# A change to a kernel

A Trainium2 kernel in raw Bass. Each change is traced through the code before it is run; then its result is given, and at the end why.

## The reference

~~~python
import numpy as np
import jax
import jax.numpy as jnp
def _softmax(x, axis=-1):
    return jax.nn.softmax(x, axis=axis)
def _gelu(x):
    return jax.nn.gelu(x, approximate=True)
def _silu(x):
    return jax.nn.silu(x)
def _sigmoid(x):
    return jax.nn.sigmoid(x)
def _layernorm(x, axis=-1, eps=1e-05):
    m = jnp.mean(x, axis=axis, keepdims=True)
    v = jnp.var(x, axis=axis, keepdims=True)
    return (x - m) / jnp.sqrt(v + eps)
def _scatter_add(tgt, idx, src, axis=0):
    return tgt.at[idx].add(src)
def _segment_sum(src, seg, n):
    return jax.ops.segment_sum(src, seg, n)
kernel_name = 'mk_rec_standalone_d1_rec_r8_07ea0b'
def setup_inputs(seed: int=0):
    np.random.seed(seed)
    _w = jnp.asarray
    def _rec_inputs():
        import jax
        import jax.numpy as jnp
        _rk = jax.random.key(seed)
        r_inputs = jax.random.uniform(jax.random.fold_in(_rk, 1), (1024, 12500), jnp.float32, 0.0, 1)
        return r_inputs
    r_inputs = _rec_inputs()
    def _L0_rec_setup():
        import jax, jax.numpy as jnp
        import numpy as np
        BATCH = 256
        BUCKETS = 12500
        DIM = 64
        key = jax.random.key(seed)
        k1, k2 = jax.random.split(key)
        inputs = jax.random.uniform(k1, (BATCH, BUCKETS), dtype=jnp.float32)
        embeddings = jax.random.normal(k2, (BUCKETS, DIM), dtype=jnp.float32)
        return {'inputs': inputs, 'embeddings': embeddings}
    _L0_rec_all = _L0_rec_setup()
    _L0_rec_in = {k: v for k, v in _L0_rec_all.items() if k in ('embeddings',)}
    del _L0_rec_all
    return {'r_inputs': r_inputs, 'L0_rec_embeddings': _L0_rec_in['embeddings']}
def reference(r_inputs, L0_rec_embeddings):
    import jax
    import jax.numpy as jnp
    def _L0_rec_ref(inputs, embeddings):
        import jax, jax.numpy as jnp
        import numpy as np
        BATCH = 256
        BUCKETS = 12500
        DIM = 64
        out = jnp.matmul(inputs, embeddings)
        s = jnp.sum(inputs, axis=-1, keepdims=True)
        out = jnp.where(s > 0, out / s, jnp.zeros_like(out))
        return out
    y = _L0_rec_ref(r_inputs, L0_rec_embeddings)
    return y
_drawn_inputs = setup_inputs
def setup_inputs(seed=0):
    import zlib
    import numpy as np
    out = dict(_drawn_inputs(seed))
    spreads = {}
    factors = {}
    for name, (base, spread) in spreads.items():
        noise = np.random.default_rng([zlib.crc32(name.encode()), seed]).standard_normal(out[name].shape)
        drawn = base * np.exp(spread * noise) if base else spread * noise
        out[name] = jnp.asarray(drawn.astype(out[name].dtype))
    for name, factor in factors.items():
        out[name] = (out[name] * factor).astype(out[name].dtype)
    return out
~~~

## The kernel

This version passes the check below.

~~~python
import concourse.bass as bass
from concourse import mybir
from contextlib import ExitStack
def rec_kernel(nc: bass.Bass, x: bass.AP, emb: bass.AP, out: bass.AP):
    fp32 = mybir.dt.float32
    bf16 = mybir.dt.bfloat16
    u32 = mybir.dt.uint32
    ALU = mybir.AluOpType
    ACT = mybir.ActivationFunctionType
    AX = mybir.AxisListType
    BATCH, BUCKETS = x.shape
    DIM = emb.shape[1]
    P = 128
    ROWS = 32
    QUARTERS = P // ROWS
    QCOLS = BUCKETS // QUARTERS
    PAIR = 2 * ROWS
    PAIRS = 7
    CHUNKS = 2 * PAIRS
    COLS = PAIRS * PAIR
    STEPS = -(-QCOLS // COLS)
    LAST = STEPS - 1
    LAST_COLS = QCOLS - LAST * COLS
    LAST_FULL = LAST_COLS // PAIR
    LAST_REST = LAST_COLS % PAIR
    TILES = 4
    GROUPS = BATCH // ROWS // TILES
    TROWS = GROUPS * ROWS
    LOOPED = 6
    SPLIT = 4
    PARTS = [(0, SPLIT), (SPLIT, PAIRS)]
    assert LOOPED == LAST and LOOPED % 2 == 0 and QCOLS * QUARTERS == BUCKETS
    x_view = x.rearrange("(g r) (i k) -> i r g k", r=ROWS, i=QUARTERS)
    def emb_rows(i, start, pairs):
        a = i * QCOLS + start
        return emb[bass.ds(a, pairs * PAIR), :].rearrange("(q r t) d -> r q (t d)", r=ROWS, t=2)
    ctx = ExitStack()
    with ctx:
        def sb(name, shape, dt=fp32):
            return ctx.enter_context(nc.sbuf_tensor(name, shape, dt))
        def ps(name):
            return ctx.enter_context(nc.psum_tensor(name, [P, 512], fp32))
        def sem(name):
            return ctx.enter_context(nc.semaphore(name))
        xt = [sb(f"x_tile{k}", [P, GROUPS, COLS]) for k in range(TILES)]
        tt = [sb(f"transposed{k}", [P, CHUNKS, TROWS]) for k in range(TILES)]
        et = [sb(f"emb{n}", [P, PAIRS, 2 * DIM]) for n in range(2)]
        e_last = sb("emb_last", [P, PAIRS, 2 * DIM])
        dump = sb("dump", [P, GROUPS, COLS], bf16)
        table_dump = sb("table_dump", [P, 1])
        partial = sb("partial_sums", [P, STEPS + 1, TILES * GROUPS])
        quarter_sums = sb("quarter_sums", [P, TILES * GROUPS])
        ident = sb("ident", [P, P])
        fold = sb("fold", [P, ROWS])
        zeros = sb("zeros", [P, TROWS], bf16)
        acc_sb = [sb(f"acc_sb{h}", [P, TROWS]) for h in range(2)]
        rowsum = sb("rowsum", [P, TILES * 2])
        inverse = sb("inverse", [P, TILES * 2])
        positive = sb("positive", [P, TILES * 2], u32)
        scaled = sb("scaled", [P, 4, 2, DIM])
        result = sb("result", [P, 4, 2, DIM])
        acc = [ps(f"acc{h}") for h in range(2)]
        sum_ps = ps("sum_ps")
        flip = [ps(f"flip{h}") for h in range(2)]
        x_landed = [[sem(f"x_landed{q}_{k}") for k in range(TILES)] for q in range(2)]
        part_landed = [[sem(f"part_landed{q}_{m}") for m in range(2)] for q in range(2)]
        e_landed = [sem(f"e_landed{n}") for n in range(2)]
        e_last_landed = sem("e_last_landed")
        tile_transposed = sem("tile_transposed")
        tile_summed = sem("tile_summed")
        half_multiplied = [sem(f"half_multiplied{h}") for h in range(2)]
        zeros_ready = sem("zeros_ready")
        pads_ready = sem("pads_ready")
        pad_cleared = sem("pad_cleared")
        ident_zeroed = sem("ident_zeroed")
        ident_ready = sem("ident_ready")
        fold_ready = sem("fold_ready")
        quarters_ready = sem("quarters_ready")
        sums_folded = sem("sums_folded")
        scale_ready = sem("scale_ready")
        sums_copied = sem("sums_copied")
        part_summed = sem("part_summed")
        acc_copied = sem("acc_copied")
        flipped = sem("flipped")
        result_zeroed = sem("result_zeroed")
        scaled_ready = sem("scaled_ready")
        result_ready = sem("result_ready")
        stored = sem("stored")
        block = ctx.enter_context(nc.Block())
        LOWER, UPPER = (1, 0), (2, 3)
        def tile_landed(eng, k, done):
            eng.wait_ge(x_landed[0][k], done)
            eng.wait_ge(x_landed[1][k], done)
        def part_in(eng, m):
            eng.wait_ge(part_landed[0][m], 64)
            eng.wait_ge(part_landed[1][m], 64)
        def held(eng, value):
            return value if isinstance(value, int) else eng.snap(value)
        def load_x(eng, quarters, k, start, cols=COLS):
            for i in quarters:
                eng.dma_start(xt[k][ROWS * i:ROWS * (i + 1), :, 0:cols],
                              x_view[i, :, GROUPS * k:GROUPS * (k + 1), bass.ds(start, cols)]
                              ).then_inc(x_landed[quarters is UPPER][k], 16)
        def part_cols(m):
            q0, q1 = PARTS[m]
            return q0 * PAIR, min(q1 * PAIR, LAST_COLS)
        def load_part(eng, quarters, m):
            c0, c1 = part_cols(m)
            for k in (2, 3):
                for i in quarters:
                    eng.dma_start(xt[k][ROWS * i:ROWS * (i + 1), :, c0:c1],
                                  x_view[i, :, GROUPS * k:GROUPS * (k + 1), LAST * COLS + c0:LAST * COLS + c1]
                                  ).then_inc(part_landed[quarters is UPPER][m], 16)
        def load_e(eng, n, start):
            for i in reversed(range(QUARTERS)):
                eng.dma_start(et[n][ROWS * i:ROWS * (i + 1), :, :],
                              emb_rows(i, start, PAIRS)).then_inc(e_landed[n], 16)
        def load_e_last(eng):
            eng.wait_ge(pads_ready, 1)
            for i in range(QUARTERS):
                p = ROWS * i
                start = LAST * COLS
                eng.dma_start(e_last[p:p + ROWS, 0:LAST_FULL, :],
                              emb_rows(i, start, LAST_FULL)).then_inc(e_last_landed, 16)
                row = i * QCOLS + start + LAST_FULL * PAIR
                both = LAST_REST // 2
                eng.dma_start(e_last[p:p + both, LAST_FULL, :],
                              emb[row:row + 2 * both, :].rearrange("(r t) d -> r (t d)", t=2)
                              ).then_inc(e_last_landed, 16)
                if LAST_REST % 2:
                    eng.dma_start(e_last[p + both:p + both + 1, LAST_FULL, 0:DIM],
                                  emb[row + 2 * both:row + 2 * both + 1, :]).then_inc(e_last_landed, 16)
        def slot_free(eng, done):
            eng.wait_ge(tile_transposed, done)
            eng.wait_ge(tile_summed, done)
        def load_last_step(eng, quarters, between=None):
            for k in range(2):
                slot_free(eng, 4 * (LAST - 1) + k + 1)
                load_x(eng, quarters, k, LAST * COLS, LAST_COLS)
            if between:
                between(eng)
            slot_free(eng, 4 * LAST)
            for m in range(2):
                load_part(eng, quarters, m)
        E_LAST = 16 * QUARTERS * (2 + LAST_REST % 2)
        @block.sync
        def _(sp):
            load_x(sp, LOWER, 0, 0)
            load_e(sp, 0, 0)
            for k in range(1, TILES):
                load_x(sp, LOWER, k, 0)
            def next_step(s, n):
                start = held(sp, (s + 1) * COLS)
                e_free = held(sp, s + 1)
                for k in range(TILES):
                    slot_free(sp, held(sp, 4 * s + k + 1))
                    load_x(sp, LOWER, k, start)
                    if k == 1:
                        sp.wait_ge(half_multiplied[1], e_free)
                        load_e(sp, 1 - n, start)
            with sp.Fori(0, LOOPED // 2 - 1, 1) as two:
                for n in range(2):
                    next_step(two * 2 + n, n)
            next_step(LAST - 2, 0)
            load_last_step(sp, LOWER, load_e_last)
            out_view = out.rearrange("(h a u p) d -> p h u a d", h=2, a=2, u=2)
            for h in range(2):
                sp.wait_ge(result_ready, h + 1)
                for u in range(2):
                    sp.dma_start(out_view[:, h, u, :, :], result[:, 2 * h + u, :, :]).then_inc(stored, 16)
            sp.wait_ge(stored, 64)
        @block.scalar
        def _(act):
            def sum_columns(k, slot, c0, c1):
                for n in range(GROUPS):
                    last = nc.scalar.activation(dump[:, n, 0:c1 - c0], xt[k][:, n, c0:c1], ACT.Copy,
                                                accum_out=partial[:, bass.ds(slot, 1), GROUPS * k + n])
                last.then_inc(tile_summed, 1)
            act.wait_ge(zeros_ready, 1)
            nc.scalar.activation(table_dump[:], zeros[:, 0:1], ACT.Copy)
            with act.Fori(0, LOOPED, 1) as s:
                landed = held(act, 32 * (s + 1))
                for k in range(TILES):
                    done = held(act, 4 * s + k + 1)
                    tile_landed(act, k, landed)
                    sum_columns(k, s, 0, COLS)
                    act.wait_ge(tile_summed, done)
            for k in range(2):
                tile_landed(act, k, 32 * STEPS)
                act.wait_ge(tile_summed, 4 * LAST + k)
                sum_columns(k, LAST, 0, LAST_COLS)
            for n, (m, k) in enumerate(((0, 2), (0, 3), (1, 2))):
                part_in(act, m)
                act.wait_ge(tile_summed, 4 * LAST + 2 + n)
                sum_columns(k, LAST + m, *part_cols(m))
        @block.gpsimd
        def _(pool):
            for k in range(TILES):
                load_x(pool, UPPER, k, 0)
            nc.gpsimd.memset(zeros[:], 0.0).then_inc(zeros_ready, 1)
            nc.gpsimd.memset(result[:], 0.0).then_inc(result_zeroed, 1)
            nc.gpsimd.memset(e_last[:, LAST_FULL, :], 0.0).then_inc(pads_ready, 1)
            nc.gpsimd.memset(ident[:], 0.0).then_inc(ident_zeroed, 1)
            pool.wait_ge(ident_zeroed, 1)
            nc.gpsimd.affine_select(out=ident[:], in_=ident[:], compare_op=ALU.not_equal, fill=1.0, base=0,
                                    pattern=[[-1, P]], channel_multiplier=1).then_inc(ident_ready, 1)
            with pool.Fori(0, LOOPED - 1, 1) as s:
                start = held(pool, (s + 1) * COLS)
                for k in range(TILES):
                    slot_free(pool, held(pool, 4 * s + k + 1))
                    load_x(pool, UPPER, k, start)
            load_last_step(pool, UPPER)
        @block.vector
        def _(dve):
            def transpose_tile(k):
                nc.vector.transpose(
                    tt[k][:].rearrange("p j (n c) -> p n j c", c=ROWS),
                    xt[k][:].rearrange("p n (q r t) -> p (n q) t r", t=2, r=ROWS)).then_inc(tile_transposed, 1)
            def clear_pad(k):
                nc.vector.memset(xt[k][:, :, LAST_COLS:COLS], 0.0).then_inc(pad_cleared, 1)
            dve.wait_ge(ident_ready, 1)
            nc.vector.tensor_reduce(fold[:], ident[:].rearrange("p (i r) -> p r i", r=ROWS),
                                    AX.X, ALU.add).then_inc(fold_ready, 1)
            with dve.Fori(0, LOOPED, 1) as s:
                landed = held(dve, 32 * (s + 1))
                free = held(dve, s + 1)
                for k in range(TILES):
                    tile_landed(dve, k, landed)
                    if k % 2 == 0:
                        dve.wait_ge(half_multiplied[k // 2], free)
                    transpose_tile(k)
            for k in range(2):
                tile_landed(dve, k, 32 * STEPS)
                clear_pad(k)
                if k == 0:
                    dve.wait_ge(half_multiplied[0], STEPS)
                dve.wait_ge(pad_cleared, k + 1)
                transpose_tile(k)
            def transpose_part(m):
                q0, q1 = PARTS[m]
                part_in(dve, m)
                if m == 0:
                    clear_pad(2)
                    clear_pad(3)
                    dve.wait_ge(half_multiplied[1], STEPS)
                    dve.wait_ge(pad_cleared, 4)
                for k in (2, 3):
                    for t in range(2):
                        last = nc.vector.transpose(
                            tt[k][:, 2 * q0 + t:2 * q1:2, :].rearrange("p q (n c) -> p n q c", c=ROWS),
                            xt[k][:, :, q0 * PAIR:q1 * PAIR].rearrange("p n (q r t) -> p t n q r",
                                                                       t=2, r=ROWS)[:, t])
                    last.then_inc(tile_transposed, 1)
            def sum_steps(h):
                g = slice(16 * h, 16 * h + 16)
                nc.vector.tensor_reduce(quarter_sums[:, g], partial[:, 0:STEPS + h, g].rearrange("p s g -> p g s"),
                                        AX.X, ALU.add).then_inc(quarters_ready, 1)
            def copy_acc(h):
                dve.wait_ge(half_multiplied[h], STEPS + 1)
                nc.vector.tensor_copy(acc_sb[h][:], acc[h][:, 0:TROWS]).then_inc(acc_copied, 1)
            def per_block(t, h):
                v = t[:, 4 * h:4 * h + 4].rearrange("p (a u) -> p u a", a=2)
                return v.unsqueeze(3).broadcast_to((P, 2, 2, DIM))
            def scales(h):
                b = slice(4 * h, 4 * h + 4)
                dve.wait_ge(sums_folded, h + 1)
                nc.vector.tensor_copy(rowsum[:, b], sum_ps[:, b]).then_inc(sums_copied, 1)
                dve.wait_ge(sums_copied, h + 1)
                nc.vector.tensor_scalar(positive[:, b], rowsum[:, b], 0.0, None, ALU.is_gt).then_inc(scale_ready, 1)
                nc.vector.reciprocal(inverse[:, b], rowsum[:, b]).then_inc(scale_ready, 1)
            def finish(h):
                blocks = slice(2 * h, 2 * h + 2)
                dve.wait_ge(scale_ready, 2 * h + 2)
                dve.wait_ge(flipped, h + 1)
                nc.vector.tensor_tensor(
                    scaled[:, blocks, :, :],
                    flip[h][:, 0:2 * P].rearrange("p (u a d) -> p u a d", u=2, a=2),
                    per_block(inverse, h), ALU.mult).then_inc(scaled_ready, 1)
                dve.wait_ge(scaled_ready, h + 1)
                if h == 0:
                    dve.wait_ge(result_zeroed, 1)
                nc.vector.copy_predicated(result[:, blocks, :, :], per_block(positive, h),
                                          scaled[:, blocks, :, :]).then_inc(result_ready, 1)
            transpose_part(0)
            copy_acc(0)
            dve.wait_ge(tile_summed, 4 * LAST + 2)
            sum_steps(0)
            transpose_part(1)
            c0, c1 = part_cols(1)
            nc.vector.tensor_reduce(partial[:, STEPS, 3 * GROUPS:4 * GROUPS], xt[3][:, :, c0:c1],
                                    AX.X, ALU.add).then_inc(part_summed, 1)
            scales(0)
            finish(0)
            dve.wait_ge(part_summed, 1)
            dve.wait_ge(tile_summed, 4 * LAST + 5)
            sum_steps(1)
            copy_acc(1)
            scales(1)
            finish(1)
        @block.tensor
        def _(pe):
            def multiply(h, e, chunks=range(CHUNKS), final=False):
                for j in chunks:
                    for a in range(2):
                        mm = nc.tensor.matmul(acc[h][64 * a:64 * a + 64, 0:TROWS],
                                              e[:, j // 2, DIM * (j % 2):DIM * (j % 2 + 1)],
                                              tt[2 * h + a][:, j, :],
                                              start=False, stop=final and j == CHUNKS - 1)
                return mm
            pe.wait_ge(zeros_ready, 1)
            for h in range(2):
                for a in range(2):
                    mm = nc.tensor.matmul(acc[h][64 * a:64 * a + 64, 0:TROWS], zeros[:, 0:DIM], zeros[:],
                                          start=True, stop=False)
                mm.then_inc(half_multiplied[h], 1)
            with pe.Fori(0, LOOPED // 2, 1) as two:
                for n in range(2):
                    pe.wait_ge(e_landed[n], 64 * two + 64)
                    for h in range(2):
                        pe.wait_ge(tile_transposed, 8 * two + (4 * n + 2 * h + 2))
                        multiply(h, et[n]).then_inc(half_multiplied[h], 1)
            def fold_sums(h):
                pe.wait_ge(quarters_ready, h + 1)
                by_part = quarter_sums[:].rearrange("p (b w) -> p w b", w=4)
                for w in range(4):
                    mm = nc.tensor.matmul(sum_ps[ROWS * w:ROWS * (w + 1), 4 * h:4 * h + 4], fold[:],
                                          by_part[:, w, 4 * h:4 * h + 4], start=True, stop=True)
                mm.then_inc(sums_folded, 1)
            def flip_half(h):
                pe.wait_ge(acc_copied, h + 1)
                for u in range(2):
                    mm = nc.tensor.transpose(flip[h][:, P * u:P * (u + 1)],
                                             acc_sb[h][:, P * u:P * (u + 1)], ident[:])
                mm.then_inc(flipped, 1)
            pe.wait_ge(e_last_landed, E_LAST)
            pe.wait_ge(tile_transposed, 4 * LAST + 2)
            multiply(0, e_last, final=True).then_inc(half_multiplied[0], 1)
            pe.wait_ge(tile_transposed, 4 * LAST + 4)
            multiply(1, e_last, range(0, 2 * SPLIT))
            pe.wait_ge(fold_ready, 1)
            fold_sums(0)
            flip_half(0)
            pe.wait_ge(tile_transposed, 4 * LAST + 6)
            multiply(1, e_last, range(2 * SPLIT, CHUNKS), final=True).then_inc(half_multiplied[1], 1)
            fold_sums(1)
            flip_half(1)
_INS = ["r_inputs", "L0_rec_embeddings"]
_OUTS = [((1024, 64), "float32")]
def kernel(**inputs):
    import numpy as _np
    import concourse.bacc as _bacc
    from concourse import mybir as _mybir
    from concourse.bass_utils import run_bass_kernel_spmd as _run
    nc = _bacc.Bacc("TRN2", target_bir_lowering=False, num_devices=1)
    arrays, args = {}, []
    for name in _INS:
        a = _np.ascontiguousarray(inputs[name])
        arrays[f"in_{name}_dram"] = a
        args.append(nc.dram_tensor(f"in_{name}_dram", a.shape, _mybir.dt.from_np(a.dtype), kind="ExternalInput").ap())
    for i, (shape, dtype) in enumerate(_OUTS):
        dt = _mybir.dt.from_np(_np.dtype(dtype))
        args.append(nc.dram_tensor(f"out_{i}_dram", shape, dt, kind="ExternalOutput").ap())
    rec_kernel(nc, *args)
    r = _run(nc, [arrays], core_ids=[0])
    got = tuple(r.results[0][f"out_{i}_dram"] for i in range(len(_OUTS)))
    return got[0]
~~~

## The check

Each version is built for the chip and then run in the instruction-level simulator with its race detector on. The run must end, and the outputs must be finite and agree with the reference within bounds. A version can fail by a data race, a semaphore race, a deadlock, NaN or inf, wrong values, a read of memory that it has not written, or a refusal by the build. The simulator fills memory that was never written with NaN and refuses most reads of bytes that still belong to an earlier tile.

## Change 1, to the kernel above

~~~diff
--- before.py
+++ after.py
@@ -27,8 +27,8 @@
     GROUPS = BATCH // ROWS // TILES
     TROWS = GROUPS * ROWS
     LOOPED = 6
-    SPLIT = 4
-    PARTS = [(0, SPLIT), (SPLIT, PAIRS)]
+    PARTS = [(0, 3), (3, 5), (5, 7)]
+    SLOTS = STEPS + 2
     assert LOOPED == LAST and LOOPED % 2 == 0 and QCOLS * QUARTERS == BUCKETS
     x_view = x.rearrange("(g r) (i k) -> i r g k", r=ROWS, i=QUARTERS)
     def emb_rows(i, start, pairs):
@@ -42,13 +42,14 @@
             return ctx.enter_context(nc.psum_tensor(name, [P, 512], fp32))
         def sem(name):
             return ctx.enter_context(nc.semaphore(name))
-        xt = [sb(f"x_tile{k}", [P, GROUPS, COLS]) for k in range(TILES)]
+        x_all = sb("x_all", [P, TILES * GROUPS, COLS])
+        xt = [x_all[:, GROUPS * k:GROUPS * (k + 1), :] for k in range(TILES)]
         tt = [sb(f"transposed{k}", [P, CHUNKS, TROWS]) for k in range(TILES)]
         et = [sb(f"emb{n}", [P, PAIRS, 2 * DIM]) for n in range(2)]
         e_last = sb("emb_last", [P, PAIRS, 2 * DIM])
         dump = sb("dump", [P, GROUPS, COLS], bf16)
         table_dump = sb("table_dump", [P, 1])
-        partial = sb("partial_sums", [P, STEPS + 1, TILES * GROUPS])
+        partial = sb("partial_sums", [P, SLOTS, TILES * GROUPS])
         quarter_sums = sb("quarter_sums", [P, TILES * GROUPS])
         ident = sb("ident", [P, P])
         fold = sb("fold", [P, ROWS])
@@ -60,10 +61,10 @@
         scaled = sb("scaled", [P, 4, 2, DIM])
         result = sb("result", [P, 4, 2, DIM])
         acc = [ps(f"acc{h}") for h in range(2)]
-        sum_ps = ps("sum_ps")
+        sum_ps = [ps(f"sum_ps{h}") for h in range(2)]
         flip = [ps(f"flip{h}") for h in range(2)]
         x_landed = [[sem(f"x_landed{q}_{k}") for k in range(TILES)] for q in range(2)]
-        part_landed = [[sem(f"part_landed{q}_{m}") for m in range(2)] for q in range(2)]
+        part_landed = [[sem(f"part_landed{h}_{m}") for m in range(len(PARTS))] for h in range(2)]
         e_landed = [sem(f"e_landed{n}") for n in range(2)]
         e_last_landed = sem("e_last_landed")
         tile_transposed = sem("tile_transposed")
@@ -80,8 +81,9 @@
         scale_ready = sem("scale_ready")
         sums_copied = sem("sums_copied")
         part_summed = sem("part_summed")
-        acc_copied = sem("acc_copied")
+        acc_copied = [sem(f"acc_copied{h}") for h in range(2)]
         flipped = sem("flipped")
+        slots_zeroed = sem("slots_zeroed")
         result_zeroed = sem("result_zeroed")
         scaled_ready = sem("scaled_ready")
         result_ready = sem("result_ready")
@@ -91,9 +93,6 @@
         def tile_landed(eng, k, done):
             eng.wait_ge(x_landed[0][k], done)
             eng.wait_ge(x_landed[1][k], done)
-        def part_in(eng, m):
-            eng.wait_ge(part_landed[0][m], 64)
-            eng.wait_ge(part_landed[1][m], 64)
         def held(eng, value):
             return value if isinstance(value, int) else eng.snap(value)
         def load_x(eng, quarters, k, start, cols=COLS):
@@ -104,13 +103,21 @@
         def part_cols(m):
             q0, q1 = PARTS[m]
             return q0 * PAIR, min(q1 * PAIR, LAST_COLS)
-        def load_part(eng, quarters, m):
+        def load_part(eng, h, m):
             c0, c1 = part_cols(m)
-            for k in (2, 3):
-                for i in quarters:
-                    eng.dma_start(xt[k][ROWS * i:ROWS * (i + 1), :, c0:c1],
-                                  x_view[i, :, GROUPS * k:GROUPS * (k + 1), LAST * COLS + c0:LAST * COLS + c1]
-                                  ).then_inc(part_landed[quarters is UPPER][m], 16)
+            g = slice(2 * GROUPS * h, 2 * GROUPS * (h + 1))
+            for i in range(QUARTERS):
+                eng.dma_start(x_all[ROWS * i:ROWS * (i + 1), g, c0:c1],
+                              x_view[i, :, g, LAST * COLS + c0:LAST * COLS + c1]
+                              ).then_inc(part_landed[h][m], 16)
+        FIRST_END, MIDDLE_END = part_cols(0)[1], part_cols(1)[1]
+        ACT_SUMS = [(0, 1, 0, LAST, 0, MIDDLE_END),
+                    (0, 2, 1, LAST, 0, LAST_COLS),
+                    (1, 0, 2, LAST, 0, FIRST_END),
+                    (1, 1, 3, LAST, 0, MIDDLE_END),
+                    (1, 1, 2, LAST + 1, FIRST_END, MIDDLE_END)]
+        DVE_SUMS = [[(0, LAST + 1)],
+                    [(2, LAST + 2), (3, LAST + 1)]]
         def load_e(eng, n, start):
             for i in reversed(range(QUARTERS)):
                 eng.dma_start(et[n][ROWS * i:ROWS * (i + 1), :, :],
@@ -133,15 +140,11 @@
         def slot_free(eng, done):
             eng.wait_ge(tile_transposed, done)
             eng.wait_ge(tile_summed, done)
-        def load_last_step(eng, quarters, between=None):
-            for k in range(2):
-                slot_free(eng, 4 * (LAST - 1) + k + 1)
-                load_x(eng, quarters, k, LAST * COLS, LAST_COLS)
-            if between:
-                between(eng)
-            slot_free(eng, 4 * LAST)
-            for m in range(2):
-                load_part(eng, quarters, m)
+        def load_last_step(eng, parts):
+            for h in range(2):
+                slot_free(eng, 4 * (LAST - 1) + 2 * h + 2)
+                for m in parts:
+                    load_part(eng, h, m)
         E_LAST = 16 * QUARTERS * (2 + LAST_REST % 2)
         @block.sync
         def _(sp):
@@ -149,6 +152,7 @@
             load_e(sp, 0, 0)
             for k in range(1, TILES):
                 load_x(sp, LOWER, k, 0)
+            load_e_last(sp)
             def next_step(s, n):
                 start = held(sp, (s + 1) * COLS)
                 e_free = held(sp, s + 1)
@@ -162,7 +166,7 @@
                 for n in range(2):
                     next_step(two * 2 + n, n)
             next_step(LAST - 2, 0)
-            load_last_step(sp, LOWER, load_e_last)
+            load_last_step(sp, (0, 1))
             out_view = out.rearrange("(h a u p) d -> p h u a d", h=2, a=2, u=2)
             for h in range(2):
                 sp.wait_ge(result_ready, h + 1)
@@ -185,21 +189,21 @@
                     tile_landed(act, k, landed)
                     sum_columns(k, s, 0, COLS)
                     act.wait_ge(tile_summed, done)
-            for k in range(2):
-                tile_landed(act, k, 32 * STEPS)
-                act.wait_ge(tile_summed, 4 * LAST + k)
-                sum_columns(k, LAST, 0, LAST_COLS)
-            for n, (m, k) in enumerate(((0, 2), (0, 3), (1, 2))):
-                part_in(act, m)
-                act.wait_ge(tile_summed, 4 * LAST + 2 + n)
-                sum_columns(k, LAST + m, *part_cols(m))
+            act.wait_ge(slots_zeroed, 1)
+            for n, (h, m, k, slot, c0, c1) in enumerate(ACT_SUMS):
+                act.wait_ge(part_landed[h][m], 64)
+                sum_columns(k, slot, c0, c1)
+                act.wait_ge(tile_summed, 4 * LAST + 1 + n)
+            act.wait_ge(half_multiplied[1], STEPS + 1)
+            nc.scalar.copy(acc_sb[1][:], acc[1][:, 0:TROWS]).then_inc(acc_copied[1], 1)
         @block.gpsimd
         def _(pool):
+            nc.gpsimd.memset(e_last[:, LAST_FULL, :], 0.0).then_inc(pads_ready, 1)
             for k in range(TILES):
                 load_x(pool, UPPER, k, 0)
             nc.gpsimd.memset(zeros[:], 0.0).then_inc(zeros_ready, 1)
+            nc.gpsimd.memset(partial[:, STEPS:, :], 0.0).then_inc(slots_zeroed, 1)
             nc.gpsimd.memset(result[:], 0.0).then_inc(result_zeroed, 1)
-            nc.gpsimd.memset(e_last[:, LAST_FULL, :], 0.0).then_inc(pads_ready, 1)
             nc.gpsimd.memset(ident[:], 0.0).then_inc(ident_zeroed, 1)
             pool.wait_ge(ident_zeroed, 1)
             nc.gpsimd.affine_select(out=ident[:], in_=ident[:], compare_op=ALU.not_equal, fill=1.0, base=0,
@@ -209,13 +213,13 @@
                 for k in range(TILES):
                     slot_free(pool, held(pool, 4 * s + k + 1))
                     load_x(pool, UPPER, k, start)
-            load_last_step(pool, UPPER)
+            load_last_step(pool, (2,))
         @block.vector
         def _(dve):
             def transpose_tile(k):
                 nc.vector.transpose(
                     tt[k][:].rearrange("p j (n c) -> p n j c", c=ROWS),
-                    xt[k][:].rearrange("p n (q r t) -> p (n q) t r", t=2, r=ROWS)).then_inc(tile_transposed, 1)
+                    xt[k].rearrange("p n (q r t) -> p (n q) t r", t=2, r=ROWS)).then_inc(tile_transposed, 1)
             def clear_pad(k):
                 nc.vector.memset(xt[k][:, :, LAST_COLS:COLS], 0.0).then_inc(pad_cleared, 1)
             dve.wait_ge(ident_ready, 1)
@@ -229,42 +233,37 @@
                     if k % 2 == 0:
                         dve.wait_ge(half_multiplied[k // 2], free)
                     transpose_tile(k)
-            for k in range(2):
-                tile_landed(dve, k, 32 * STEPS)
-                clear_pad(k)
-                if k == 0:
-                    dve.wait_ge(half_multiplied[0], STEPS)
-                dve.wait_ge(pad_cleared, k + 1)
-                transpose_tile(k)
-            def transpose_part(m):
+            def transpose_part(h, m):
                 q0, q1 = PARTS[m]
-                part_in(dve, m)
+                dve.wait_ge(part_landed[h][m], 64)
                 if m == 0:
-                    clear_pad(2)
-                    clear_pad(3)
-                    dve.wait_ge(half_multiplied[1], STEPS)
-                    dve.wait_ge(pad_cleared, 4)
-                for k in (2, 3):
+                    for k in (2 * h, 2 * h + 1):
+                        nc.vector.memset(xt[k][:, :, LAST_COLS:COLS], 0.0).then_inc(pad_cleared, 1)
+                    dve.wait_ge(half_multiplied[h], STEPS)
+                    dve.wait_ge(pad_cleared, 2 * h + 2)
+                for k in (2 * h, 2 * h + 1):
                     for t in range(2):
                         last = nc.vector.transpose(
                             tt[k][:, 2 * q0 + t:2 * q1:2, :].rearrange("p q (n c) -> p n q c", c=ROWS),
                             xt[k][:, :, q0 * PAIR:q1 * PAIR].rearrange("p n (q r t) -> p t n q r",
                                                                        t=2, r=ROWS)[:, t])
                     last.then_inc(tile_transposed, 1)
+            def sum_last_part(h):
+                c0, c1 = part_cols(2)
+                for k, slot in DVE_SUMS[h]:
+                    nc.vector.tensor_reduce(partial[:, slot, GROUPS * k:GROUPS * (k + 1)], xt[k][:, :, c0:c1],
+                                            AX.X, ALU.add).then_inc(part_summed, 1)
             def sum_steps(h):
                 g = slice(16 * h, 16 * h + 16)
-                nc.vector.tensor_reduce(quarter_sums[:, g], partial[:, 0:STEPS + h, g].rearrange("p s g -> p g s"),
+                nc.vector.tensor_reduce(quarter_sums[:, g], partial[:, :, g].rearrange("p s g -> p g s"),
                                         AX.X, ALU.add).then_inc(quarters_ready, 1)
-            def copy_acc(h):
-                dve.wait_ge(half_multiplied[h], STEPS + 1)
-                nc.vector.tensor_copy(acc_sb[h][:], acc[h][:, 0:TROWS]).then_inc(acc_copied, 1)
             def per_block(t, h):
                 v = t[:, 4 * h:4 * h + 4].rearrange("p (a u) -> p u a", a=2)
                 return v.unsqueeze(3).broadcast_to((P, 2, 2, DIM))
             def scales(h):
                 b = slice(4 * h, 4 * h + 4)
                 dve.wait_ge(sums_folded, h + 1)
-                nc.vector.tensor_copy(rowsum[:, b], sum_ps[:, b]).then_inc(sums_copied, 1)
+                nc.vector.tensor_copy(rowsum[:, b], sum_ps[h][:, b]).then_inc(sums_copied, 1)
                 dve.wait_ge(sums_copied, h + 1)
                 nc.vector.tensor_scalar(positive[:, b], rowsum[:, b], 0.0, None, ALU.is_gt).then_inc(scale_ready, 1)
                 nc.vector.reciprocal(inverse[:, b], rowsum[:, b]).then_inc(scale_ready, 1)
@@ -281,20 +280,24 @@
                     dve.wait_ge(result_zeroed, 1)
                 nc.vector.copy_predicated(result[:, blocks, :, :], per_block(positive, h),
                                           scaled[:, blocks, :, :]).then_inc(result_ready, 1)
-            transpose_part(0)
-            copy_acc(0)
+            for m in range(len(PARTS)):
+                transpose_part(0, m)
+            dve.wait_ge(slots_zeroed, 1)
+            sum_last_part(0)
+            transpose_part(1, 0)
+            dve.wait_ge(half_multiplied[0], STEPS + 1)
+            nc.vector.tensor_copy(acc_sb[0][:], acc[0][:, 0:TROWS]).then_inc(acc_copied[0], 1)
+            transpose_part(1, 1)
+            transpose_part(1, 2)
             dve.wait_ge(tile_summed, 4 * LAST + 2)
+            dve.wait_ge(part_summed, 1)
             sum_steps(0)
-            transpose_part(1)
-            c0, c1 = part_cols(1)
-            nc.vector.tensor_reduce(partial[:, STEPS, 3 * GROUPS:4 * GROUPS], xt[3][:, :, c0:c1],
-                                    AX.X, ALU.add).then_inc(part_summed, 1)
+            sum_last_part(1)
+            dve.wait_ge(tile_summed, 4 * LAST + len(ACT_SUMS))
+            dve.wait_ge(part_summed, 3)
+            sum_steps(1)
             scales(0)
             finish(0)
-            dve.wait_ge(part_summed, 1)
-            dve.wait_ge(tile_summed, 4 * LAST + 5)
-            sum_steps(1)
-            copy_acc(1)
             scales(1)
             finish(1)
         @block.tensor
@@ -323,25 +326,25 @@
                 pe.wait_ge(quarters_ready, h + 1)
                 by_part = quarter_sums[:].rearrange("p (b w) -> p w b", w=4)
                 for w in range(4):
-                    mm = nc.tensor.matmul(sum_ps[ROWS * w:ROWS * (w + 1), 4 * h:4 * h + 4], fold[:],
+                    mm = nc.tensor.matmul(sum_ps[h][ROWS * w:ROWS * (w + 1), 4 * h:4 * h + 4], fold[:],
                                           by_part[:, w, 4 * h:4 * h + 4], start=True, stop=True)
                 mm.then_inc(sums_folded, 1)
             def flip_half(h):
-                pe.wait_ge(acc_copied, h + 1)
+                pe.wait_ge(acc_copied[h], 1)
                 for u in range(2):
                     mm = nc.tensor.transpose(flip[h][:, P * u:P * (u + 1)],
                                              acc_sb[h][:, P * u:P * (u + 1)], ident[:])
                 mm.then_inc(flipped, 1)
             pe.wait_ge(e_last_landed, E_LAST)
-            pe.wait_ge(tile_transposed, 4 * LAST + 2)
-            multiply(0, e_last, final=True).then_inc(half_multiplied[0], 1)
-            pe.wait_ge(tile_transposed, 4 * LAST + 4)
-            multiply(1, e_last, range(0, 2 * SPLIT))
             pe.wait_ge(fold_ready, 1)
+            for h in range(2):
+                for m, (q0, q1) in enumerate(PARTS):
+                    pe.wait_ge(tile_transposed, 4 * LAST + 6 * h + 2 * (m + 1))
+                    last = multiply(h, e_last, range(2 * q0, 2 * q1), final=m == len(PARTS) - 1)
+                    if (h, m) == (1, 0):
+                        flip_half(0)
+                last.then_inc(half_multiplied[h], 1)
             fold_sums(0)
-            flip_half(0)
-            pe.wait_ge(tile_transposed, 4 * LAST + 6)
-            multiply(1, e_last, range(2 * SPLIT, CHUNKS), final=True).then_inc(half_multiplied[1], 1)
             fold_sums(1)
             flip_half(1)
 _INS = ["r_inputs", "L0_rec_embeddings"]
~~~

### Trace

1. The diff in order:
- PARTS becomes (0,3),(3,5),(5,7), and SLOTS = STEPS+2.
- The four x tiles become slices of one `x_all`.
- `partial` grows to SLOTS. `sum_ps` becomes two banks, `part_landed` is indexed by half and part, and `acc_copied` becomes two semaphores. `slots_zeroed` is new, and `part_in` goes.
- `load_part` moves 16 groups per DMA. ACT_SUMS and DVE_SUMS are new tables, and `load_last_step` is by half.
- sync issues `load_e_last` early, then parts 0 and 1. gpsimd issues part 2 and does the pad and slot memsets.
- scalar walks ACT_SUMS, then copies acc[1].
- vector transposes both halves by part, sums part 2 and reorders the tail. tensor loops over halves and parts.

2. Numbers: QCOLS = 3125, COLS = 448, STEPS = 7, LAST = 6, LAST_COLS = 437, LAST_FULL = 6, LAST_REST = 53, GROUPS = 8, TROWS = 256, SLOTS = 9. `part_cols` gives [0,192), [192,320), [320,437). The x storage keeps its size, and `partial` grows by one 128-byte slot per partition. PSUM uses 2+2+2 = 6 banks of 8.

3. Is a tile overwritten too early? `slot_free(eng, 4 * (LAST - 1) + 2 * h + 2)` needs 22 for h=0, which is tile 1 of step 5 both transposed and summed, and 24 for h=1. Both counters rise in tile order, so both tiles of the half are free. Sync writes [0,320), gpsimd writes [320,437) and the memset writes [437,448): disjoint. The memset follows `part_landed[h][0]` at 64, whose DMAs were issued after `slot_free`, so the step 5 readers are behind it.

4. Part semaphore totals: four DMAs of 16 each give 64 for every (h, m), and nothing else increments them. A wait for 64 therefore means the whole of that part, and no wait can be met by another part.

5. Early `load_e_last`: gpsimd's first instruction clears e_last[:, 6, :] and raises `pads_ready`, which sync awaits. No cycle forms, because gpsimd waits on nothing first. LAST_REST = 53 gives 26 pair rows plus one single row, so three DMAs per quarter and E_LAST = 192. The unloaded rest of that pair is zero.

6. Transposes: before the tail `tile_transposed` is 24. Each part adds 2: h=0 gives 26, 28, 30 and h=1 gives 32, 34, 36. tensor waits 24+6h+2(m+1), the same six values. `half_multiplied[h]` is 1 after the zero matmuls, 7 after six steps and 8 at the end. The vector wait for 7 protects tt before m=0, and `pad_cleared` is awaited at 2 and 4. The last part reads [320,448), with 11 zero pad columns.

7. Could the cross waits hang? tensor finishes half 0 at 30 and raises `half_multiplied[0]` to 8. vector does `transpose_part(1, 0)` first, giving 32, then copies acc[0] and raises `acc_copied[0]`. tensor, after (1,0), flips half 0, then waits 34, which vector supplies without needing the flip. For half 1, scalar waits for 8 on `half_multiplied[1]`, which precedes `fold_sums`. vector issues `sum_steps(0)` and `sum_steps(1)` before `scales(0)`. The chain has no cycle.

8. PSUM: vector reads acc[0] while tensor writes acc[1], different banks. Scalar reads acc[1] only after its last matmul. The flip uses its own bank. With `sum_ps[h]` split, `fold_sums(1)` writes another bank than the one `scales(0)` reads.

9. Row sums: tile 0 is [0,320) in slot 6 plus [320,437) in slot 7. Tile 1 is all in slot 6. Tile 2 is [0,192), [192,320), [320,437) in 6, 7, 8. Tile 3 is [0,320) in 6 and the rest in 7. Slots 7 and 8 are zeroed first, and scalar and vector both await `slots_zeroed`. `sum_steps(0)` waits 26 and part_summed 1; `sum_steps(1)` waits 29 and 3. No column is missing or doubled, and no unwritten slot is read.

10. Who orders the columns scalar reads? For the landing of the columns the loop waits only `act.wait_ge(part_landed[h][m], 64)`. Entry (1,0,2) waits [1][0] before (1,1,3) reads [0,320), so half 1 is covered. The first entry, (0,1,0,LAST,0,MIDDLE_END), waits `part_landed[0][1]` and reads tile 0 columns [0,320). Columns [0,192) were written by the part 0 DMAs, which raise `part_landed[0][0]`. Entry two, for tile 1, reads [0,437) after [0][2] and still has no wait on [0][0].

11. Does another line order it? Scalar's earlier waits are `zeros_ready`, `x_landed`, `tile_summed` up to 24, and `slots_zeroed`; none follows the part 0 DMAs of step 6. vector waits [0][0], but scalar waits on nothing vector raises there. The only link is that sync issues part 0 before part 1. The Trainium skill on DMA says completion is not FIFO per issuing engine, and that placing two DMAs on one queue is not a substitute for the first one's semaphore.

12. The counterargument: the same skill page says a semaphore increment is strongly ordered behind earlier writes of that SDMA engine. Each of these DMAs has 32 partitions outermost on both sides, hence k = 16 on both parts. On silicon a full count for part 1 would probably cover part 0. Whether the race detector credits this the printed lines do not show; by semaphores alone, the write of [0,192) and the scalar read are unordered.

13. Forecast: the tail's counts, slots, banks and pads all close. The one open place is scalar's read of x_all groups 0 to 15, columns [0,192), with no wait on `part_landed[0][0]`. A detector that takes order only from semaphores reports it on every schedule, as a data race; one that carries queue order would let the kernel pass.

Verdict before the run: it fails with a data race (chance of passing: 40 in 100).

### Result

The version passed the check.

## Why change 1 passed

A near version failed with a data race:

~~~text
PsumBankConflict: PSUM bank conflict (core 0): PE WRITE(sum_ps) and the earlier DVE READ(sum_ps) both use PSUM bank 2, partitions 0-31, and nothing orders them: the earlier instruction is DVE instruction #60 and engine PE is only synchronized with DVE instructions through #59.
Prior Instruction I-798 : DVE TensorCopy wait:S[sums_folded]>=1 out=[dt.float32@rowsum_set:[[8, 128], [1, 4]]] in=[dt.float32@sum_ps_set:[[512, 128], [1, 4]]]  update:S[sums_copied]++1
[cut]
~~~

From that version to this one:

~~~diff
--- before.py
+++ after.py
@@ -62,5 +62,5 @@
         result = sb("result", [P, 4, 2, DIM])
         acc = [ps(f"acc{h}") for h in range(2)]
-        sum_ps = ps("sum_ps")
+        sum_ps = [ps(f"sum_ps{h}") for h in range(2)]
         flip = [ps(f"flip{h}") for h in range(2)]
         x_landed = [[sem(f"x_landed{q}_{k}") for k in range(TILES)] for q in range(2)]
@@ -264,5 +264,5 @@
                 b = slice(4 * h, 4 * h + 4)
                 dve.wait_ge(sums_folded, h + 1)
-                nc.vector.tensor_copy(rowsum[:, b], sum_ps[:, b]).then_inc(sums_copied, 1)
+                nc.vector.tensor_copy(rowsum[:, b], sum_ps[h][:, b]).then_inc(sums_copied, 1)
                 dve.wait_ge(sums_copied, h + 1)
                 nc.vector.tensor_scalar(positive[:, b], rowsum[:, b], 0.0, None, ALU.is_gt).then_inc(scale_ready, 1)
@@ -327,5 +327,5 @@
                 by_part = quarter_sums[:].rearrange("p (b w) -> p w b", w=4)
                 for w in range(4):
-                    mm = nc.tensor.matmul(sum_ps[ROWS * w:ROWS * (w + 1), 4 * h:4 * h + 4], fold[:],
+                    mm = nc.tensor.matmul(sum_ps[h][ROWS * w:ROWS * (w + 1), 4 * h:4 * h + 4], fold[:],
                                           by_part[:, w, 4 * h:4 * h + 4], start=True, stop=True)
                 mm.then_inc(sums_folded, 1)
~~~

The reordered tail made the row-sum bank the easiest thing to break. In the passing kernel `scales(0)` stood before `sum_steps(1)` on vector. The wait `pe.wait_ge(quarters_ready, h + 1)` for h=1 therefore also put `fold_sums(1)` behind the copy out of `sum_ps`. Now `sum_steps(1)` comes before `scales(0)`, so `quarters_ready` at 2 says nothing about that copy.

The near version kept one `sum_ps`. Its message names a PE write and the earlier DVE TensorCopy, which waits on `sums_folded` >= 1, both in bank 2, partitions 0-31. PE is synchronized with DVE only through #59, likely the `sum_steps(1)` reduce, while the copy is #60. The columns differ (0-3 and 4-7), yet the bank is shared. `sum_ps = [ps(f"sum_ps{h}") for h in range(2)]` gives each half its own bank.

The rule comes from the message, and the Trainium skill's PSUM page agrees: two engines must be kept apart by bank and quadrant, not by address.

The scalar read of tile 0 columns [0,192) passed too. Sync issues part 0 before part 1, and `part_landed[0][1]` is awaited at 64. Likely the detector credits that queue order; no message states it.

The trace in hindsight. The verdict went wrong. Step 13 was conditional: a detector that takes order only from semaphores would report the gap "on every schedule", and one that carries queue order would let the kernel pass. The verdict chose the first, although step 12 had left that open.

Step 11 used "completion is not FIFO per issuing engine" too widely. The Trainium skill's DMA page gives as its case a later k = 1 DMA behind a k = 16 one. Here every part DMA has 32 partitions outermost on both sides, so k = 16. All part 0 and part 1 DMAs of the half come from sync in order, and each increment lands after every earlier write of its SDMA engine. A full 64 on `part_landed[0][1]` thus covers part 0. This holds on the chip by the page; not run there. Entry two is covered as well, since entry one already waited on `part_landed[0][1]`.

Step 8 closed the real risk in one correct sentence, but did not say that moving `sum_steps(1)` before `scales(0)` had removed the old ordering. The other counts recompute correctly.

To carry over. When a reorder moves a semaphore's producer ahead of a PSUM read, recheck which reads the consumer's wait still covers, by bank. Before calling a missing DMA wait a race, check whether the same queue issued both DMAs on the same engines and whether the later one's full count is awaited.
